# A change to a kernel

A Trainium2 kernel in raw Bass. Each change is traced through the code before it is run; then its result is given, and at the end why.

## The inputs

The reference program's inputs, by name, type and shape:

~~~text
L0_attn_x: float32 [2, 1024, 128]
L0_attn_in_proj_w: float32 [512, 128]
L0_attn_conv_w: float32 [256, 1, 4]
L0_attn_conv_b: float32 [256]
L0_attn_x_proj_w: float32 [96, 256]
L0_attn_dt_proj_w: float32 [256, 64]
L0_attn_dt_proj_b: float32 [256]
L0_attn_A_log: float32 [256, 16]
L0_attn_Dp: float32 [256]
L0_attn_out_proj_w: float32 [128, 256]
L0_ffn_weight: float32 [128, 128]
L0_ffn_bias: float32 [128]
L1_attn_A_log: float32 [16]
L1_attn_B: float32 [16, 128]
L1_attn_C: float32 [128, 16]
L1_attn_D: float32 [128]
L1_attn_W_delta: float32 [128, 128]
L1_attn_b_delta: float32 [128]
L1_ffn_Wr: float32 [128, 8]
L1_ffn_norm_w: float32 [8, 128]
L1_ffn_Wg: float32 [8, 128, 256]
L1_ffn_Wu: float32 [8, 128, 256]
L1_ffn_Wd: float32 [8, 256, 128]
L1_ffn_f_norm: float32 [128]
L1_ffn_fWg: float32 [128, 64]
L1_ffn_fWu: float32 [128, 64]
L1_ffn_fWd: float32 [64, 128]
~~~

## The kernel

This version passes the check below. Parts that the changes do not touch are left out, as marked.

~~~python
from contextlib import ExitStack
import concourse.bass as bass
from concourse import mybir
F32 = mybir.dt.float32
F32R = mybir.dt.float32r
F16 = mybir.dt.float16
BF16 = mybir.dt.bfloat16
F8 = mybir.dt.float8e4
U32 = mybir.dt.uint32
ALU = mybir.AluOpType
ACT = mybir.ActivationFunctionType
AX = mybir.AxisListType
P = 128
BATCH, LENGTH = 2, 1024
TOKENS = BATCH * LENGTH
CHUNK = 512
BLOCKS = CHUNK // P
CHUNKS = TOKENS // CHUNK
PER_BATCH = LENGTH // CHUNK
HALVES = 2
INNER = HALVES * P
STATE = 16
RANK = 64
TAPS = 4
EXPERTS = 8
# ... lines 26 to 28 left out
LN_EPS = 1e-5
RMS_EPS = 1e-6
RING = 3
STEPS = CHUNKS * STATE
# ... lines 33 to 38 stand in the diff
    "out_proj": HALVES * P, "ffn_w": P, "ffn_b": P, "l1_b": STATE, "l1_c": P, "l1_d": 1, "l1_delta": P,
    "l1_delta_b": 1, "l1_a_log": 1, "router": EXPERTS, "norm_w": EXPERTS, "f_norm": 1,
# ... lines 41 to 48 left out
class Marks:
    def __init__(self, sem, names):
        self.sem, self.names = sem, names.split()
        assert len(set(self.names)) == len(self.names)
    def done(self, c, name):
        return c * len(self.names) + self.names.index(name) + 1
def build(nc, x_t, params, w_gate, w_up, w_down, b_dram, weight_dram, out):
    with ExitStack() as ctx:
        def sb(name, shape, dt=F32):
            return ctx.enter_context(nc.sbuf_tensor(name, shape, dt))
        def bank(name):
            return ctx.enter_context(nc.psum_tensor(name, [P, 512], F32))
        def sem(name):
            return ctx.enter_context(nc.semaphore(name))
        par = sb("par", [P, PARAM_COLS])
        def par_of(name):
            a, w = AT[name]
            return par[:, a:a + w]
        ident = par_of("ident")
# ... lines 68 to 80 left out
        l1_rate = sb("l1_rate", [STATE, 1])
# ... lines 82 to 84 left out
        ffn_half = sb("ffn_half", [P, P], F8)
# ... lines 86 to 92 stand in the diff
        hidden = sb("hidden", [P, 2, 2, CHUNK])
        weight_row = sb("weight_row", [P, GROUP, CHUNK])
        acc_t = sb("acc_t", [P, CHUNK])
        x1 = sb("x1", [P, BLOCKS, P])
        acc = acc_t[:, :].rearrange("p (j d) -> p j d", j=BLOCKS)
        hn = x1
# ... lines 99 to 102 left out
        sp_relu = weight_row[:, 0:2, :]
        yg_t = hidden[:, 0, :, :]
        l1_ln = l1_abs = gelu[:, 0, 0, :]
        l1_exp = gelu[:, 0, 1, :]
        l1_relu = gelu[:, 1, 0, :]
        l1_sp = l1_t = gelu[:, 1, 1, :]
        l1_step, l1_decay = gelu[0:STATE, 2, 0, :], gelu[0:STATE, 2, 1, :]
# ... lines 110 to 115 left out
        sp_exp = sb("sp_exp", [P, HALVES, CHUNK])
        sp_ln = sp_abs
        delta = sb("delta", [P, 2, HALVES, CHUNK])
        du = sb("du", [P, 2, HALVES, CHUNK])
        y = sb("y", [P, 2, BLOCKS, INNER])
        b_row = sb("b_row", [P, 2, 2, CHUNK])
        decay = sb("decay", [P, RING, HALVES, CHUNK])
        drive = sb("drive", [P, RING, HALVES, CHUNK])
        state = sb("state", [P, 2, HALVES, CHUNK])
# ... lines 125 to 131 stand in the diff
        x1_q = sb("x1_q", [P, CHUNK], F8)
        ffn_out = sb("ffn_out", [P, BLOCKS, P], F16)
        r2 = x2 = x1_bias
        x2_t = sb("x2_t", [P, CHUNK])
        l1_state = sb("l1_state", [STATE, 2, CHUNK])
        mean_sq = sb("mean_sq", [P, BLOCKS])
        rms = sb("rms", [P, BLOCKS])
        rms_inv = sb("rms_inv", [P, BLOCKS])
        scale3 = sb("scale3", [P, BLOCKS])
        shift3 = sb("shift3", [P, BLOCKS])
        x3 = sb("x3", [P, BLOCKS, P])
# ... lines 143 to 147 left out
        exps = sb("exps", [P, BLOCKS, EXPERTS])
# ... lines 149 to 160 left out
        late = sb("late", [P, BLOCKS, EXPERTS])
        kept = sb("kept", [P, BLOCKS])
        weight0 = sb("weight0", [P, BLOCKS, EXPERTS])
        net_weight = sb("net_weight", [P, BLOCKS, NETS])
        weight, overflow = net_weight[:, :, 0:EXPERTS], net_weight[:, :, EXPERTS]
        weight_t = sb("weight_t", [NETS, CHUNK])
        weight_sum = sb("weight_sum", [P, BLOCKS])
# ... lines 168 to 174 stand in the diff
        ps_pre = bank("ps_pre")
        ps_h = [bank("ps_h0"), bank("ps_h1")]
        ps_g = [bank("ps_g0"), bank("ps_g1")]
        ps_u = [bank("ps_u0"), bank("ps_u1")]
        ps_acc = bank("ps_acc")
        loaded_first = sem("loaded_first")
        loaded_x = [sem(f"loaded_x{c}") for c in range(CHUNKS)]
# ... lines 182 to 185 left out
        stored = sem("stored")
        pool_const = sem("pool_const")
        setup_dve = Marks(sem("setup_dve"), "diag zero skip_diag rate ones clip small_a clip_half half_a "
                          "big small mask diff mix cast before l1_diag side_g side_u")
        setup_act = Marks(sem("setup_act"), "a_exp l1_exp conv0 conv1")
        setup_pe = Marks(sem("setup_pe"), "conv0 conv1")
        split_dve = sem("split_dve")
        pre_pe = Marks(sem("pre_pe"), "conv0 conv1 res0 res1 low crows dt0 dt1 skip0 skip1")
        pre_act = Marks(sem("pre_act"), "u0 u1 gate0 gate1 low crows abs0 relu0 abs1 relu1 exp0 exp1 ln0 ln1 y0 y1")
        pre_dve = Marks(sem("pre_dve"), "t0 a0 b0 t1 a1 b1 delta0 delta1 du0 du1")
        rows_out = sem("rows_out")
        rows_in = [sem(f"rows_in{i}") for i in range(2)]
        decay_act = sem("decay_act")
        drive_pool = sem("drive_pool")
        state_dve = sem("state_dve")
        carry_dve = sem("carry_dve")
# ... lines 202 to 211 stand in the diff
        gelu_act = sem("gelu_act")
        weighted_pool = sem("weighted_pool")
        up_pe = sem("up_pe")
# ... lines 215 to 223 stand in the diff
            return c // PER_BATCH, c % PER_BATCH * CHUNK
        def block_of(ap, j):
# ... lines 226 to 265 stand in the diff
            sp.dma_start(par[:, 0:FIRST_COLS], params[:, 0:FIRST_COLS]).then_inc(loaded_first, 16)
# ... lines 267 to 283 left out
            def pre(c, k):
                if k == 2:
                    after(sp, pre_act, c, "low")
                    if c >= 2:
                        for i in range(2):
                            sp.wait_ge(rows_in[i], 16 * STATE // 4 * (c - 1))
                    sp.dma_start(b_dram[c % 2], low[RANK:RANK + STATE, c % 2, :]).then_inc(rows_out, 16)
            def step(c, n):
                g = c * STATE + n
                if g == 0:
                    pair(0)
# ... lines 295 to 301 stand in the diff
                    sp.dma_start(weight_dram[:, :], weight_t[:, :]).then_inc(weights_out, 16)
            def rows(c, i):
                if i == 0:
                    sp.wait_ge(weights_out, 16 * (c + 1))
                if c or i:
                    sp.wait_ge(weighted_pool, NETS * c + GROUP * i)
                elif i == 0:
                    after(sp, setup_pe, 0, "conv1")
# ... lines 310 to 315 stand in the diff
            run(pre=pre, step=step, tail=tail, rows=rows, fin=fin)
            sp.wait_ge(stored, 16 * CHUNKS)
        @block.tensor
        def _(pe):
            mm, turn = nc.tensor.matmul, nc.tensor.transpose
# ... lines 321 to 393 left out
            def tail(c, k):
                q = c % 2
                b, t0 = tokens(c)
                if k == 0:
                    after(pe, tail_dve, c, "yg")
                    if c:
                        pe.wait_ge(hidden_dve, NETS * c)
                        pe.wait_ge(gelu_act, NETS * c)
                    for h in range(HALVES):
# ... lines 403 to 409 stand in the diff
                        mm(block_of(ps_u[1][:, :], j), x_in[:, b, t:t + P], ident, start=True, stop=False)
# ... lines 411 to 423 left out
                if k == 4:
# ... lines 425 to 429 left out
                    mm(ps_u[0][:, :], par_of("l1_delta"), x2_t[:, :], start=True, stop=True).then_inc(tail_pe.sem, 1)
                    mm(ps_u[1][0:STATE, :], par_of("l1_b"), x2_t[:, :], start=True, stop=True).then_inc(tail_pe.sem, 1)
# ... lines 432 to 455 stand in the diff
                        mm(o, before[:, :], picked[:, j, :], start=True, stop=False)
                        for i in range(j):
# ... lines 458 to 463 stand in the diff
                    last.then_inc(tail_pe.sem, 1)
            def layer_in(banks, kind, e, released):
                for f in range(2):
                    if released:
# ... lines 468 to 471 left out
                return last
            def gate(c, e):
# ... lines 474 to 480 stand in the diff
                        pe.wait_ge(loaded_down, 16)
                else:
                    pe.wait_ge(gelu_act, m)
                if e < EXPERTS:
                    layer_in(ps_g, "wg", e, None).then_inc(gate_pe, 1)
                else:
                    mm(ps_g[0][0:SIDE, :], side_g[:, :], hn_t[:, :], start=True, stop=True).then_inc(gate_pe, 1)
            def up(c, e):
                m = NETS * c + e
                if e:
                    pe.wait_ge(hidden_dve, m)
                else:
                    after(pe, tail_dve, c, "late")
                if e < EXPERTS:
                    layer_in(ps_u, "wu", e, None).then_inc(up_pe, 1)
                else:
                    mm(ps_u[0][0:SIDE, :], side_u[:, :], hn_t[:, :], start=True, stop=True).then_inc(up_pe, 1)
            def down(c, e):
# ... lines 499 to 505 left out
                else:
# ... lines 507 to 512 stand in the diff
                last.then_inc(fin_pe.sem, 1)
# ... lines 514 to 516 left out
        def _(act):
            def do(marks, out_, in_, func, **kw):
                nc.scalar.activation(out_, in_, func, **kw).then_inc(marks.sem, 1)
            def copy(marks, out_, in_, **kw):
# ... lines 521 to 526 stand in the diff
                for h in range(HALVES):
                    after(act, setup_pe, 0, f"conv{h}")
                    copy(setup_act, conv_proj[:, h, :, :], ps_h[h][:, :].rearrange("p (k d) -> p k d", k=TAPS))
            def pre(c, k):
                q = c % 2
                if k == 0:
                    for h in range(HALVES):
                        after(act, pre_pe, c, f"conv{h}")
                        if c and h == 0:
                            after(act, pre_dve, c - 1, "du1")
                            after(act, pre_pe, c - 1, "skip1")
                        do(pre_act, u[:, h, :], ps_pre[:, :], ACT.Silu, bias=conv_b[:, h:h + 1])
                if k == 1:
                    for g in range(2):
                        after(act, pre_pe, c, f"res{g}")
                        if c >= 2 and g == 0:
# ... lines 543 to 548 stand in the diff
                        act.wait_ge(rows_out, 16 * (c - 1))
                    copy(pre_act, low[:, q, :], ps_pre[0:RANK + STATE, :])
                if k == 3:
                    after(act, pre_pe, c, "crows")
                    if c >= 2:
                        act.wait_ge(y_dve, 2 * STATE * (c - 1))
                    copy(pre_act, c_rows[:, q, :, :], ps_pre[:, 0:BLOCKS * STATE].rearrange("p (j n) -> p j n", j=BLOCKS))
                if k == 4:
                    for h in range(HALVES):
                        after(act, pre_pe, c, f"dt{h}")
                        do(pre_act, sp_abs[:, h, :], ps_pre[:, :], ACT.Abs, bias=dt_b[:, h:h + 1])
                        if c and h == 0:
                            after(act, pre_dve, c - 1, "delta1")
                        do(pre_act, sp_relu[:, h, :], ps_pre[:, :], ACT.Relu, bias=dt_b[:, h:h + 1])
                    for h in range(HALVES):
                        after(act, pre_act, c, f"abs{h}")
                        do(pre_act, sp_exp[:, h, :], sp_abs[:, h, :], ACT.Exp, scale=-1.0)
                    for h in range(HALVES):
                        after(act, pre_act, c, f"exp{h}")
                        do(pre_act, sp_ln[:, h, :], sp_exp[:, h, :], ACT.Ln, bias=1.0)
                if k == 5:
                    for g in range(2):
                        after(act, pre_pe, c, f"skip{g}")
                        if c >= 2 and g == 0:
                            after(act, tail_pe, c - 2, "yg1")
                        copy(pre_act, y[:, q, 2 * g:2 * g + 2, :], ps_pre[:, :].rearrange("p (j d) -> p j d", j=2))
            def step(c, n):
# ... lines 576 to 582 left out
# ... lines 583 to 588 stand in the diff
                        act.wait_ge(down_pe, NETS * c)
                    for h in range(HALVES):
# ... lines 591 to 644 stand in the diff
                    copy(tail_act, weight_t[:, :], ps_g[1][0:NETS, :])
            def gate(c, e):
                m = NETS * c + e
                act.wait_ge(gate_pe, m + 1)
                if m >= GROUP:
                    act.wait_ge(hidden_dve, m - GROUP + 1)
                if e < EXPERTS:
                    for f in range(2):
                        last = nc.scalar.activation(gelu[:, m % GROUP, f, :], ps_g[f][:, :], ACT.Gelu)
# ... lines 654 to 676 stand in the diff
                    after(pool, pre_dve, c, "du1")
# ... lines 678 to 680 left out
# ... lines 681 to 704 stand in the diff
                pool.wait_ge(weights_in, 16 * (m // GROUP + 1))
# ... lines 706 to 714 stand in the diff
            def do(marks, ins):
                ins.then_inc(marks.sem, 1)
            def own(marks, c, name):
                dve.wait_ge(marks.sem, marks.done(c, name))
# ... lines 719 to 751 left out
                do(setup_dve, v.tensor_copy(before[:, :], par_of("before")))
# ... lines 753 to 757 left out
            def split(e):
                norm = par_of("norm_w")[:, e:e + 1]
                for i, (kind, loaded) in enumerate((("wg", loaded_gate), ("wu", loaded_up))):
                    dve.wait_ge(loaded, 16)
                    high, low_part = (x[:, e, :] for x in w_in[kind])
                    v.tensor_scalar(high, w_loaded[kind][:, e, :], norm, None, ALU.mult).then_inc(split_dve, 1)
# ... lines 764 to 790 stand in the diff
                    after(dve, pre_act, c, "y1")
                else:
                    dve.wait_ge(y_dve, 2 * g)
                for i in range(2):
                    dve.wait_ge(turned_pe, 2 * g + i + 1)
                    for jj in range(2):
                        j = 2 * i + jj
                        last = v.scalar_tensor_tensor(y[:, c % 2, j, :], ps_h[i][:, jj * INNER:(jj + 1) * INNER],
                                                      c_rows[:, c % 2, j, n:n + 1], y[:, c % 2, j, :], ALU.mult, ALU.add)
                    last.then_inc(y_dve, 1)
            def step(c, n):
                g = c * STATE + n
                first = c % PER_BATCH == 0
                dve.wait_ge(drive_pool, g + 1)
                cc, nn = divmod(g - 2, STATE)
                if g >= 2 and cc % PER_BATCH == 0:
                    dve.wait_ge(carry_dve, (cc // PER_BATCH) * STATE + nn + 1)
                for h in range(HALVES):
                    dve.wait_ge(decay_act, 2 * g + h + 1)
                    if not first:
# ... lines 811 to 825 stand in the diff
                do(marks, last)
                own(marks, c, st)
# ... lines 828 to 836 stand in the diff
                q = c % 2
                if k == 0:
                    dve.wait_ge(y_dve, 2 * STATE * (c + 1))
                    do(tail_dve, v.tensor_tensor(y[:, q, :, :], y[:, q, :, :], res_gate[:, q, :, :], ALU.mult))
# ... lines 841 to 856 stand in the diff
                    own(tail_dve, c, "a")
# ... lines 858 to 864 stand in the diff
                    first = c % PER_BATCH == 0
# ... lines 866 to 887 stand in the diff
                    own(tail_dve, c, "lg")
# ... lines 889 to 894 stand in the diff
# ... lines 895 to 909 left out
                    for pick, i in ((pick1, 0), (pick2, 1)):
                        do(tail_dve, v.tensor_tensor(pick[:, :, :], index,
# ... lines 912 to 918 stand in the diff
                    do(tail_dve, v.scalar_tensor_tensor(late[:, :, :], counts, float(CAPACITY), picked[:, :, :],
# ... lines 920 to 936 left out
            def join(c, e):
# ... lines 938 to 940 left out
                if m >= 2:
                    dve.wait_ge(down_pe, m - 1)
                for f in range(2 if e < EXPERTS else 1):
                    w = P if e < EXPERTS else SIDE
# ... lines 945 to 967 stand in the diff
# ... lines 968 to 1019 left out
~~~

## The check

Each version is built for the chip and then run in the instruction-level simulator with its race detector on. The run must end, and the outputs must be finite and agree with the reference within bounds. A version can fail by a data race, a semaphore race, a deadlock, NaN or inf, wrong values, a read of memory that it has not written, or a refusal by the build. The simulator fills memory that was never written with NaN and refuses most reads of bytes that still belong to an earlier tile. The race detector takes semaphore waits and drains, with what follows from them, as order. Queue order serves between TensorE's matmuls and transposes, except in the row-tile case below; on another engine it does not order a compute instruction's write after an earlier compute instruction's read, whatever the distance. It also counts as data races, when nothing orders them, two engines on one PSUM bank and 32-partition quadrant, reads included; two matmuls from different row tiles of one tiling mode into one bank and quadrant; and two Pool instructions in which different Q7 cores both read or both write the same 16 partitions, the cores being counted from each operand's start partition. A wait on an engine's compute instruction covers its earlier compute instructions. Most reads of SBUF or PSUM bytes last written under another tensor's name are refused, padding included.

## Change 1, to the kernel above

~~~diff
--- before.py
+++ after.py
@@ -33,6 +33,7 @@
 LEAD = 2
 GROUP = 3
 NETS = EXPERTS + 1
+EXP_LN = "natural_log_exp_and_others"
 PARAMS = {
     "ident": P, "conv_w": HALVES * TAPS, "conv_b": HALVES, "dt_b": HALVES, "a_log": HALVES * STATE,
     "skip": HALVES, "in_x": HALVES * P, "in_res": INNER, "x_proj": HALVES * 96, "dt_proj": INNER,
@@ -86,7 +87,7 @@
         ffn_q = sb("ffn_q", [P, P], F16)
         before = sb("before", [P, P], BF16)
         ones = sb("ones", [P, P], BF16)
-        minus_half = sb("minus_half", [P, BLOCKS])
+        eps = sb("eps", [P, 2])
         side_g = sb("side_g", [P, SIDE])
         side_u = sb("side_u", [P, SIDE])
         gelu = sb("gelu", [P, GROUP, 2, CHUNK])
@@ -125,7 +126,7 @@
         carry = sb("carry", [P, HALVES, STATE])
         stats = sb("stats", [P, BLOCKS, 6])
         moments = sb("moments", [P, BLOCKS, 2])
-        var_eps = sb("var_eps", [P, BLOCKS])
+        var_log = sb("var_log", [P, BLOCKS])
         rstd = sb("rstd", [P, BLOCKS])
         shift = sb("shift", [P, BLOCKS])
         x1_bias = sb("x1_bias", [P, BLOCKS, P])
@@ -168,7 +169,7 @@
         x_weight = sb("x_weight", [P, BLOCKS])
         stats4 = sb("stats4", [P, BLOCKS, 6])
         moments4 = sb("moments4", [P, BLOCKS, 2])
-        var_eps4 = sb("var_eps4", [P, BLOCKS])
+        var_log4 = sb("var_log4", [P, BLOCKS])
         rstd4 = sb("rstd4", [P, BLOCKS])
         shift4 = sb("shift4", [P, BLOCKS])
         result = sb("result", [P, BLOCKS, P])
@@ -202,10 +203,11 @@
         turned_pe = sem("turned_pe")
         y_dve = sem("y_dve")
         tail_pe = Marks(sem("tail_pe"), "yg0 yg1 r1 x1t ffn x2t dlt bx mean r3 hnt logits counts wt")
-        tail_act = Marks(sem("tail_act"), "yg0 yg1 x1 x1q ffn x2 x2t abs relu exp ln step decay x3 hn hnt hi exps wt")
+        tail_act = Marks(sem("tail_act"), "yg0 yg1 l1 rstd1 x1 x1q ffn l2 rstd2 x2 x2t abs exp ln relu step decay "
+                         "l3 rstd3 l4 rms hn hnt hi x3 exps wt")
         tail_dve = Marks(sem("tail_dve"), "yg st1 mo1 sh1 r2 st2 mo2 sh2 t a b sp drive scan st3 mo3 vr msq sh3 inv s3 "
                          "f3 lo lg top cen tot tinv probs sort where wf p1 p2 picked late over kept w0 w wsum xw red psum pbef")
-        tail_pool = Marks(sem("tail_pool"), "v1 rstd1 bias v2 rstd2 v3 rstd3 v4 rms")
+        tail_pool = Marks(sem("tail_pool"), "bias")
         weights_out = sem("weights_out")
         weights_in = sem("weights_in")
         gate_pe = sem("gate_pe")
@@ -215,9 +217,8 @@
         hidden_dve = sem("hidden_dve")
         down_pe = sem("down_pe")
         fin_pe = Marks(sem("fin_pe"), "acc")
-        fin_act = Marks(sem("fin_act"), "acc_t result")
+        fin_act = Marks(sem("fin_act"), "acc_t l rstd result")
         fin_dve = Marks(sem("fin_dve"), "acc st mo sh")
-        fin_pool = Marks(sem("fin_pool"), "v rstd")
         def after(eng, marks, c, name):
             eng.wait_ge(marks.sem, marks.done(c, name))
         def tokens(c):
@@ -226,40 +227,44 @@
             return ap[:, j * P:(j + 1) * P]
         def blocks_of(ap):
             return ap.rearrange("p (j d) -> p j d", j=BLOCKS)
-        PRE_PARTS, TAIL_PARTS = 6, 9
-        SLOTS = [("pre", k, k) for k in range(PRE_PARTS)]
-        SLOTS += [("tail", k, 16 + t) for k, t in enumerate((0, 1, 2, 2, 3, 4, 5, 6, 6))]
-        for i in range(NETS // GROUP):
-            at = 16 + 6 + 3 * i
+        PRE, DELTA, DU = (0, 1, 2, 3, 5, 7), 6.5, 8
+        TAIL = (0.5, 2, 2.5, 3.5, 4, 5.5, 6, 6.5, 7, 7, 8, 8.5, 8.5)
+        GATE = (8.5, 11, 13.5)
+        SLOTS = [("pre", k, at) for k, at in enumerate(PRE)] + [("delta", 0, DELTA), ("du", 0, DU)]
+        SLOTS += [("tail", k, STATE + at) for k, at in enumerate(TAIL)]
+        for i, at in enumerate(GATE):
+            at += STATE
             SLOTS += [("rows", i, at - (i > 0))]
-            SLOTS += [("gate", GROUP * i + e, at) for e in range(GROUP)]
-            SLOTS += [("up", GROUP * i + e, at + e) for e in range(GROUP)]
-            SLOTS += [("join", GROUP * i + e, at + e + 1) for e in range(GROUP)]
-            SLOTS += [("down", GROUP * i + e, at + e + 2) for e in range(GROUP)]
-        SLOTS += [("fin", 0, 33)]
-        LAST = 16 * CHUNKS + 18
+            for e in range(GROUP):
+                net, up_at = GROUP * i + e, at + 0.5 + e * 0.8
+                SLOTS += [("gate", net, at), ("up", net, up_at), ("join", net, up_at + 1), ("down", net, up_at + 1.5)]
+        SLOTS += [("fin", 0, 2 * STATE + 1), ("fin", 1, 2 * STATE + 1.5), ("fin", 2, 2 * STATE + 2)]
+        SLOTS = sorted(((kind, k, int(2 * at)) for kind, k, at in SLOTS), key=lambda x: -x[2])
+        HALF_STEPS = 2 * STEPS + max(at for _, _, at in SLOTS) - 2 * STATE + 1
         def run(lead=0, **parts):
-            for k in range(PRE_PARTS):
-                if "pre" in parts:
-                    parts["pre"](0, k)
+            def part(kind, c, k):
+                if kind in parts:
+                    parts[kind](c, k)
+            for kind, k, at in sorted(SLOTS, key=lambda x: x[2]):
+                if at < 2 * STATE and kind in ("pre", "delta", "du"):
+                    part(kind, 0, k)
             for g in range(lead):
-                parts["step"](*divmod(g, STATE))
-            for slot in range(LAST):
-                if "step" in parts and slot + lead < STEPS:
-                    parts["step"](*divmod(slot + lead, STATE))
-                if slot == STEPS and "flush" in parts:
-                    parts["flush"](CHUNKS - 1, 0)
-                for kind, k, at in sorted(SLOTS, key=lambda x: -x[2]):
-                    if at < STATE:
-                        c = slot // STATE + 1 if slot % STATE == at else -1
-                        if not 0 < c < CHUNKS:
-                            continue
-                    elif (slot - at) % STATE == 0 and 0 <= (slot - at) // STATE < CHUNKS:
-                        c = (slot - at) // STATE
-                    else:
-                        continue
-                    if kind in parts:
-                        parts[kind](c, k)
+                part("step", *divmod(g, STATE))
+            for half in range(HALF_STEPS):
+                g = half // 2
+                if half % 2 == 0 and g + lead < STEPS:
+                    part("step", *divmod(g + lead, STATE))
+                if half % 2 and g <= STEPS:
+                    part("finish", *divmod(g, STATE))
+                for kind, k, at in SLOTS:
+                    if kind in ("pre", "delta", "du"):
+                        c = (half - at) // (2 * STATE) + 1
+                        if (half - at) % (2 * STATE) == 0 and 0 < c < CHUNKS:
+                            part(kind, c, k)
+                    elif (half - at) % (2 * STATE) == 0 and 0 <= (half - at) // (2 * STATE) + 1 - 0 <= CHUNKS:
+                        c = (half - at) // (2 * STATE)
+                        if 0 <= c < CHUNKS:
+                            part(kind, c, k)
         block = ctx.enter_context(nc.Block())
         @block.sync
         def _(sp):
@@ -295,7 +300,7 @@
                 if g % 2 == 0 and g + 2 < STEPS:
                     pair(g // 2 + 1)
             def tail(c, k):
-                if k == 8:
+                if k == 12:
                     after(sp, tail_act, c, "wt")
                     if c:
                         sp.wait_ge(weights_in, 16 * (NETS // GROUP) * c)
@@ -310,6 +315,8 @@
                 sp.dma_start(weight_row[:, :, :], weight_dram[None, GROUP * i:GROUP * (i + 1), :]
                              .broadcast_to([P, GROUP, CHUNK])).then_inc(weights_in, 16)
             def fin(c, k):
+                if k < 2:
+                    return
                 after(sp, fin_act, c, "result")
                 sp.dma_start(out[c * CHUNK:(c + 1) * CHUNK, :].rearrange("(j t) d -> t j d", j=BLOCKS),
                              result[:, :, :]).then_inc(stored, 16)
@@ -403,7 +410,6 @@
                         for j in range(BLOCKS):
                             last = turn(block_of((ps_g[0], ps_u[0])[h][:, :], j), y[:, q, j, h * P:(h + 1) * P], ident)
                         last.then_inc(tail_pe.sem, 1)
-                if k == 1:
                     after(pe, tail_act, c, "yg1")
                     for j in range(BLOCKS):
                         t = TAPS - 1 + t0 + j * P
@@ -432,24 +438,24 @@
                 if k == 5:
                     after(pe, tail_dve, c, "sp")
                     mm(ps_g[1][0:STATE, :], mean_w[:, :], l1_sp[:, :], start=True, stop=True).then_inc(tail_pe.sem, 1)
+                if k == 6:
                     after(pe, tail_dve, c, "scan")
                     for j in range(BLOCKS):
                         mm(block_of(ps_g[0][:, :], j), x2_t[:, j * P:(j + 1) * P], l1_diag[:, :], start=True, stop=False)
                         last = mm(block_of(ps_g[0][:, :], j), l1_state[:, q, j * P:(j + 1) * P],
                                   par_of("l1_c")[0:STATE, :], start=False, stop=True)
                     last.then_inc(tail_pe.sem, 1)
-                if k == 6:
+                if k == 9:
                     after(pe, tail_act, c, "hn")
                     for j in range(BLOCKS):
                         last = turn(block_of(ps_u[0][:, :], j), hn[:, j, :], ident)
                     last.then_inc(tail_pe.sem, 1)
-                if k == 7:
                     after(pe, tail_act, c, "hnt")
                     for j in range(BLOCKS):
                         last = mm(ps_g[1][:, j * EXPERTS:(j + 1) * EXPERTS], hn_t[:, j * P:(j + 1) * P],
                                   par_of("router"), start=True, stop=True)
                     last.then_inc(tail_pe.sem, 1)
-                if k == 8:
+                if k == 11:
                     after(pe, tail_dve, c, "picked")
                     for j in range(BLOCKS):
                         o = ps_u[1][:, j * EXPERTS:(j + 1) * EXPERTS]
@@ -458,6 +464,7 @@
                             mm(o, ones[:, :], picked[:, i, :], start=False, stop=False)
                         last = mm(o, ones[:, :], picked_before[:, :], start=False, stop=True)
                     last.then_inc(tail_pe.sem, 1)
+                if k == 12:
                     after(pe, tail_dve, c, "w")
                     for j in range(BLOCKS):
                         last = mm(ps_g[1][0:NETS, j * P:(j + 1) * P], net_weight[:, j, :], ident, start=True, stop=True)
@@ -474,7 +481,7 @@
                 m = NETS * c + e
                 if e == 0:
                     after(pe, tail_dve, c, "lo")
-                    after(pe, tail_act, c, "wt")
+                    after(pe, tail_act, c, "x3")
                     if c == 0:
                         pe.wait_ge(split_dve, 4 * EXPERTS)
                         after(pe, setup_dve, 0, "side_u")
@@ -507,6 +514,8 @@
                     last = mm(ps_acc[:, :], par_of("side_d")[0:SIDE, :], hidden[0:SIDE, m % 2, 0, :], start=False, stop=True)
                 last.then_inc(down_pe, 1)
             def fin(c, k):
+                if k:
+                    return
                 after(pe, fin_act, c, "acc_t")
                 for j in range(BLOCKS):
                     last = turn(block_of(ps_acc[:, :], j), acc_t[:, j * P:(j + 1) * P], ident)
@@ -521,6 +530,7 @@
                 nc.scalar.copy(out_, in_, **kw).then_inc(marks.sem, 1)
             def setup():
                 act.wait_ge(loaded_first, 16)
+                act.wait_ge(pool_const, 3)
                 do(setup_act, decay_rate[:, :, :], par_of("a_log").rearrange("p (h n) -> p h n", h=HALVES), ACT.Exp)
                 act.wait_ge(loaded_rest, 16)
                 do(setup_act, l1_rate[:, :], par_of("l1_a_log")[0:STATE, :], ACT.Exp)
@@ -543,6 +553,7 @@
                             after(act, tail_dve, c - 2, "yg")
                         do(pre_act, res_gate[:, q, 2 * g:2 * g + 2, :],
                            ps_pre[:, :].rearrange("p (j d) -> p j d", j=2), ACT.Silu)
+                    nc.scalar.preload_act_table_set(EXP_LN)
                 if k == 2:
                     after(act, pre_pe, c, "low")
                     if c >= 2:
@@ -583,6 +594,15 @@
                 for h in range(HALVES):
                     nc.scalar.activation(decay[:, g % RING, h, :], delta[:, c % 2, h, :], ACT.Exp,
                                          scale=decay_rate[:, h, n:n + 1]).then_inc(decay_act, 1)
+            def rsqrt(marks, c, log, log_name, in_, eps_, out_):
+                do(marks, log, in_, ACT.Ln, bias=eps_)
+                after(act, marks, c, log_name)
+                do(marks, out_, log, ACT.Exp, scale=-0.5)
+            def normalise(marks, out_, of, scales, shifts):
+                for j in range(BLOCKS):
+                    last = nc.scalar.activation(out_[:, j, :], of(j), ACT.Identity,
+                                                bias=shifts[:, j:j + 1], scale=scales[:, j:j + 1])
+                last.then_inc(marks.sem, 1)
             def tail(c, k):
                 if k == 0:
                     if c:
@@ -591,54 +611,51 @@
                         after(act, tail_pe, c, f"yg{h}")
                         copy(tail_act, yg_t[:, h, :], (ps_g[0], ps_u[0])[h][:, :])
                 if k == 1:
+                    after(act, tail_dve, c, "mo1")
+                    rsqrt(tail_act, c, var_log[:, :], "l1", moments[:, :, 1], eps[:, 0:1], rstd[:, :])
+                if k == 2:
                     after(act, tail_dve, c, "sh1")
-                    for j in range(BLOCKS):
-                        last = nc.scalar.activation(x1[:, j, :], block_of(ps_u[1][:, :], j), ACT.Identity,
-                                                    bias=shift[:, j:j + 1], scale=rstd[:, j:j + 1])
-                    last.then_inc(tail_act.sem, 1)
-                if k == 2:
+                    normalise(tail_act, x1, lambda j: block_of(ps_u[1][:, :], j), rstd, shift)
                     after(act, tail_pe, c, "x1t")
                     copy(tail_act, x1_q[:, :], ps_g[1][:, :], saturate=False)
                     after(act, tail_pe, c, "ffn")
                     copy(tail_act, ffn_out[:, :, :], blocks_of(ps_u[0][:, :]))
                 if k == 3:
+                    after(act, tail_dve, c, "mo2")
+                    rsqrt(tail_act, c, var_log[:, :], "l2", moments[:, :, 1], eps[:, 0:1], rstd[:, :])
+                if k == 4:
                     after(act, tail_dve, c, "sh2")
-                    for j in range(BLOCKS):
-                        last = nc.scalar.activation(x2[:, j, :], r2[:, j, :], ACT.Identity,
-                                                    bias=shift[:, j:j + 1], scale=rstd[:, j:j + 1])
-                    last.then_inc(tail_act.sem, 1)
-                if k == 4:
+                    normalise(tail_act, x2, lambda j: r2[:, j, :], rstd, shift)
                     after(act, tail_pe, c, "x2t")
                     copy(tail_act, x2_t[:, :], ps_g[0][:, :])
                     after(act, tail_pe, c, "dlt")
-                    do(tail_act, l1_abs[:, :], ps_u[0][:, :], ACT.Abs, bias=par_of("l1_delta_b"))
-                    do(tail_act, l1_relu[:, :], ps_u[0][:, :], ACT.Relu, bias=par_of("l1_delta_b"))
+                    do(tail_act, l1_abs, ps_u[0][:, :], ACT.Abs, bias=par_of("l1_delta_b"))
                     after(act, tail_act, c, "abs")
-                    do(tail_act, l1_exp[:, :], l1_abs[:, :], ACT.Exp, scale=-1.0)
+                    do(tail_act, l1_exp, l1_abs, ACT.Exp, scale=-1.0)
                     after(act, tail_act, c, "exp")
-                    do(tail_act, l1_ln[:, :], l1_exp[:, :], ACT.Ln, bias=1.0)
+                    do(tail_act, l1_ln, l1_exp, ACT.Ln, bias=1.0)
+                    do(tail_act, l1_relu, ps_u[0][:, :], ACT.Relu, bias=par_of("l1_delta_b"))
                 if k == 5:
                     after(act, tail_pe, c, "mean")
-                    copy(tail_act, l1_step[:, :], ps_g[1][0:STATE, :])
-                    do(tail_act, l1_decay[:, :], ps_g[1][0:STATE, :], ACT.Exp, scale=l1_rate[:, :])
-                if k == 6:
-                    after(act, tail_dve, c, "sh3")
-                    for j in range(BLOCKS):
-                        last = nc.scalar.activation(x3[:, j, :], block_of(ps_g[0][:, :], j), ACT.Identity,
-                                                    bias=shift[:, j:j + 1], scale=rstd[:, j:j + 1])
-                    last.then_inc(tail_act.sem, 1)
+                    copy(tail_act, l1_step, ps_g[1][0:STATE, :])
+                    do(tail_act, l1_decay, ps_g[1][0:STATE, :], ACT.Exp, scale=l1_rate[:, :])
+                if k == 7:
+                    after(act, tail_dve, c, "mo3")
+                    rsqrt(tail_act, c, var_log[:, :], "l3", moments[:, :, 1], eps[:, 0:1], rstd[:, :])
+                if k == 8:
+                    after(act, tail_dve, c, "msq")
+                    rsqrt(tail_act, c, var_log[:, :], "l4", mean_sq[:, :], eps[:, 1:2], rms[:, :])
+                if k == 9:
                     after(act, tail_dve, c, "f3")
-                    for j in range(BLOCKS):
-                        last = nc.scalar.activation(hn[:, j, :], block_of(ps_g[0][:, :], j), ACT.Identity,
-                                                    bias=shift3[:, j:j + 1], scale=scale3[:, j:j + 1])
-                    last.then_inc(tail_act.sem, 1)
+                    normalise(tail_act, hn, lambda j: block_of(ps_g[0][:, :], j), scale3, shift3)
                     after(act, tail_pe, c, "hnt")
                     copy(tail_act, hn_t[:, :], ps_u[0][:, :])
                     copy(tail_act, hn_parts[0][:, :], ps_u[0][:, :])
-                if k == 7:
+                    normalise(tail_act, x3, lambda j: block_of(ps_g[0][:, :], j), rstd, shift)
+                if k == 10:
                     after(act, tail_dve, c, "cen")
                     do(tail_act, exps[:, :, :], centred[:, :, :], ACT.Exp)
-                if k == 8:
+                if k == 12:
                     after(act, tail_pe, c, "wt")
                     if c:
                         act.wait_ge(weights_out, 16 * c)
@@ -654,23 +671,27 @@
                 else:
                     last = nc.scalar.activation(gelu[0:SIDE, m % GROUP, 0, :], ps_g[0][0:SIDE, :], ACT.Gelu)
                 last.then_inc(gelu_act, 1)
+                if e % GROUP == GROUP - 1:
+                    nc.scalar.preload_act_table_set(EXP_LN)
             def fin(c, k):
-                act.wait_ge(down_pe, NETS * (c + 1))
-                copy(fin_act, acc_t[:, :], ps_acc[:, :])
-                after(act, fin_dve, c, "sh")
-                if c:
-                    act.wait_ge(stored, 16 * c)
-                for j in range(BLOCKS):
-                    last = nc.scalar.activation(result[:, j, :], acc[:, j, :], ACT.Identity,
-                                                bias=shift4[:, j:j + 1], scale=rstd4[:, j:j + 1])
-                last.then_inc(fin_act.sem, 1)
+                if k == 0:
+                    act.wait_ge(down_pe, NETS * (c + 1))
+                    copy(fin_act, acc_t[:, :], ps_acc[:, :])
+                if k == 1:
+                    after(act, fin_dve, c, "mo")
+                    rsqrt(fin_act, c, var_log4[:, :], "l", moments4[:, :, 1], eps[:, 0:1], rstd4[:, :])
+                if k == 2:
+                    after(act, fin_dve, c, "sh")
+                    if c:
+                        act.wait_ge(stored, 16 * c)
+                    normalise(fin_act, result, lambda j: acc[:, j, :], rstd4, shift4)
             setup()
             run(lead=LEAD, pre=pre, step=step, tail=tail, gate=gate, fin=fin)
         @block.gpsimd
         def _(pool):
-            nc.gpsimd.memset(minus_half[:, :], -0.5).then_inc(pool_const, 1)
+            nc.gpsimd.memset(eps[:, 0:1], LN_EPS).then_inc(pool_const, 1)
             nc.gpsimd.memset(mean_w[:, :], 1.0 / P).then_inc(pool_const, 1)
-            pool.wait_ge(pool_const, 2)
+            nc.gpsimd.memset(eps[:, 1:2], RMS_EPS).then_inc(pool_const, 1)
             def step(c, n):
                 g = c * STATE + n
                 if n == 0:
@@ -681,24 +702,12 @@
                 nc.gpsimd.tensor_tensor(drive[:, g % RING, :, :], du[:, c % 2, :, :],
                                         b_row[:, g // 2 % 2, n % 2:n % 2 + 1, :].broadcast_to([P, HALVES, CHUNK]),
                                         ALU.mult).then_inc(drive_pool, 1)
-            def rsqrt(marks, c, v, in_, eps, in_name, in_marks, out_, scratch):
-                after(pool, in_marks, c, in_name)
-                nc.gpsimd.tensor_scalar(scratch[:, :], in_, 1.0, eps, ALU.mult, ALU.add).then_inc(marks.sem, 1)
-                after(pool, marks, c, v)
-                nc.gpsimd.tensor_tensor(out_, scratch[:, :], minus_half[:, :], ALU.pow).then_inc(marks.sem, 1)
             def tail(c, k):
-                if k == 1:
-                    rsqrt(tail_pool, c, "v1", moments[:, :, 1], LN_EPS, "mo1", tail_dve, rstd[:, :], var_eps)
                 if k == 2:
                     after(pool, tail_act, c, "x1")
                     nc.gpsimd.tensor_tensor(x1_bias[:, :, :], x1[:, :, :],
                                             par_of("ffn_b")[:, None, :].broadcast_to([P, BLOCKS, P]),
                                             ALU.add).then_inc(tail_pool.sem, 1)
-                if k == 3:
-                    rsqrt(tail_pool, c, "v2", moments[:, :, 1], LN_EPS, "mo2", tail_dve, rstd[:, :], var_eps)
-                if k == 6:
-                    rsqrt(tail_pool, c, "v3", moments[:, :, 1], LN_EPS, "mo3", tail_dve, rstd[:, :], var_eps)
-                    rsqrt(tail_pool, c, "v4", mean_sq[:, :], RMS_EPS, "msq", tail_dve, rms[:, :], var_eps)
             def gate(c, e):
                 m = NETS * c + e
                 pool.wait_ge(gelu_act, m + 1)
@@ -706,9 +715,7 @@
                 part = gelu[:, m % GROUP, :, :] if e < EXPERTS else gelu[0:SIDE, m % GROUP, 0:1, :]
                 row = weight_row[0:part.shape[0], m % GROUP:m % GROUP + 1, :]
                 nc.gpsimd.tensor_tensor(part, part, row.broadcast_to(list(part.shape)), ALU.mult).then_inc(weighted_pool, 1)
-            def fin(c, k):
-                rsqrt(fin_pool, c, "v", moments4[:, :, 1], LN_EPS, "mo", fin_dve, rstd4[:, :], var_eps4)
-            run(step=step, tail=tail, up=gate, fin=fin)
+            run(step=step, tail=tail, up=gate)
         @block.vector
         def _(dve):
             v = nc.vector
@@ -764,27 +771,27 @@
                     dve.wait_ge(split_dve, 4 * e + 2 * i + 1)
                     v.scalar_tensor_tensor(low_part, w_loaded[kind][:, e, :], norm, high, ALU.mult,
                                            ALU.subtract).then_inc(split_dve, 1)
-            def pre(c, k):
+            def make_delta(c, k):
                 q = c % 2
-                if k == 4:
-                    after(dve, pre_act, c, "ln1")
-                    if c >= 2:
-                        dve.wait_ge(decay_act, 2 * STATE * (c - 1))
-                    for h in range(HALVES):
-                        do(pre_dve, v.tensor_scalar(delta[:, q, h, :], sp_exp[:, h, :], 1.0, -1.0, ALU.add, ALU.add))
-                        own(pre_dve, c, f"t{h}")
-                        do(pre_dve, v.tensor_tensor(delta[:, q, h, :], sp_ln[:, h, :], delta[:, q, h, :], ALU.subtract))
-                        own(pre_dve, c, f"a{h}")
-                        do(pre_dve, v.tensor_tensor(delta[:, q, h, :], delta[:, q, h, :], sp_exp[:, h, :], ALU.add))
-                    for h in range(HALVES):
-                        own(pre_dve, c, f"b{h}")
-                        do(pre_dve, v.tensor_tensor(delta[:, q, h, :], delta[:, q, h, :], sp_relu[:, h, :], ALU.add))
-                if k == 5:
-                    if c >= 2:
-                        dve.wait_ge(drive_pool, STATE * (c - 1))
-                    for h in range(HALVES):
-                        own(pre_dve, c, f"delta{h}")
-                        do(pre_dve, v.tensor_tensor(du[:, q, h, :], delta[:, q, h, :], u[:, h, :], ALU.mult))
+                after(dve, pre_act, c, "ln1")
+                if c >= 2:
+                    dve.wait_ge(decay_act, 2 * STATE * (c - 1))
+                for h in range(HALVES):
+                    do(pre_dve, v.tensor_scalar(delta[:, q, h, :], sp_exp[:, h, :], 1.0, -1.0, ALU.add, ALU.add))
+                    own(pre_dve, c, f"t{h}")
+                    do(pre_dve, v.tensor_tensor(delta[:, q, h, :], sp_ln[:, h, :], delta[:, q, h, :], ALU.subtract))
+                    own(pre_dve, c, f"a{h}")
+                    do(pre_dve, v.tensor_tensor(delta[:, q, h, :], delta[:, q, h, :], sp_exp[:, h, :], ALU.add))
+                for h in range(HALVES):
+                    own(pre_dve, c, f"b{h}")
+                    do(pre_dve, v.tensor_tensor(delta[:, q, h, :], delta[:, q, h, :], sp_relu[:, h, :], ALU.add))
+            def make_du(c, k):
+                q = c % 2
+                if c >= 2:
+                    dve.wait_ge(drive_pool, STATE * (c - 1))
+                for h in range(HALVES):
+                    own(pre_dve, c, f"delta{h}")
+                    do(pre_dve, v.tensor_tensor(du[:, q, h, :], delta[:, q, h, :], u[:, h, :], ALU.mult))
             def add_y(g):
                 c, n = divmod(g, STATE)
                 if n == 0:
@@ -811,15 +818,15 @@
                         dve.wait_ge(carry_dve, (c // PER_BATCH) * STATE + n + 1)
                     v.tensor_tensor_scan(state[:, g % 2, h, :], decay[:, g % RING, h, :], drive[:, g % RING, h, :],
                                          0.0 if first else carry[:, h, n:n + 1], ALU.mult, ALU.add).then_inc(state_dve, 1)
+            def finish(c, n):
+                g = c * STATE + n
                 if g:
                     add_y(g - 1)
                 if c == 0 and n % 2 == 0:
                     split(n // 2)
-                if first:
+                if c < CHUNKS and c % PER_BATCH == 0:
                     dve.wait_ge(state_dve, 2 * g + 2)
                     v.tensor_copy(carry[:, :, n:n + 1], state[:, g % 2, :, CHUNK - 1:CHUNK]).then_inc(carry_dve, 1)
-            def flush(c, k):
-                add_y(STEPS - 1)
             def layer_norm_stats(marks, c, of, st, mo):
                 for j in range(BLOCKS):
                     last = v.bn_stats(stats[:, j, :], of(j))
@@ -828,9 +835,9 @@
                 for j in range(BLOCKS):
                     last = v.bn_aggr(moments[:, j, :], stats[:, j, :])
                 do(marks, last)
-            def layer_norm_shift(marks, pool_marks, c, r, sh):
-                after(dve, pool_marks, c, r)
-                do(marks, v.scalar_tensor_tensor(shift[:, :], moments[:, :, 0], -1.0, rstd[:, :], ALU.mult, ALU.mult))
+            def layer_norm_shift(marks, act_marks, c, r, means, scales, shifts):
+                after(dve, act_marks, c, r)
+                do(marks, v.scalar_tensor_tensor(shifts[:, :], means, -1.0, scales[:, :], ALU.mult, ALU.mult))
             def each(ap):
                 return ap[:, :, None].broadcast_to([P, BLOCKS, EXPERTS])
             def tail(c, k):
@@ -841,16 +848,18 @@
                 if k == 1:
                     after(dve, tail_pe, c, "r1")
                     layer_norm_stats(tail_dve, c, lambda j: block_of(ps_u[1][:, :], j), "st1", "mo1")
-                    layer_norm_shift(tail_dve, tail_pool, c, "rstd1", "sh1")
+                if k == 2:
+                    layer_norm_shift(tail_dve, tail_act, c, "rstd1", moments[:, :, 0], rstd, shift)
                 if k == 3:
                     after(dve, tail_act, c, "ffn")
                     after(dve, tail_pool, c, "bias")
                     do(tail_dve, v.tensor_tensor(r2[:, :, :], ffn_out[:, :, :], x1_bias[:, :, :], ALU.add))
                     own(tail_dve, c, "r2")
                     layer_norm_stats(tail_dve, c, lambda j: r2[:, j, :], "st2", "mo2")
-                    layer_norm_shift(tail_dve, tail_pool, c, "rstd2", "sh2")
                 if k == 4:
-                    after(dve, tail_act, c, "ln")
+                    layer_norm_shift(tail_dve, tail_act, c, "rstd2", moments[:, :, 0], rstd, shift)
+                if k == 5:
+                    after(dve, tail_act, c, "relu")
                     do(tail_dve, v.tensor_scalar(l1_t[:, :], l1_exp[:, :], 1.0, -1.0, ALU.add, ALU.add))
                     own(tail_dve, c, "t")
                     do(tail_dve, v.tensor_tensor(l1_t[:, :], l1_ln[:, :], l1_t[:, :], ALU.subtract))
@@ -858,7 +867,7 @@
                     do(tail_dve, v.tensor_tensor(l1_t[:, :], l1_t[:, :], l1_exp[:, :], ALU.add))
                     own(tail_dve, c, "b")
                     do(tail_dve, v.tensor_tensor(l1_sp[:, :], l1_t[:, :], l1_relu[:, :], ALU.add))
-                if k == 5:
+                if k == 6:
                     after(dve, tail_act, c, "decay")
                     do(tail_dve, v.tensor_tensor(l1_drive[:, :], l1_step[:, :], ps_u[1][0:STATE, :], ALU.mult))
                     own(tail_dve, c, "drive")
@@ -866,22 +875,24 @@
                     do(tail_dve, v.tensor_tensor_scan(l1_state[:, q, :], l1_decay[:, :], l1_drive[:, :],
                                                       0.0 if first else l1_state[:, 1 - q, CHUNK - 1:CHUNK],
                                                       ALU.mult, ALU.add))
-                if k == 6:
+                if k == 7:
                     after(dve, tail_pe, c, "r3")
                     layer_norm_stats(tail_dve, c, lambda j: block_of(ps_g[0][:, :], j), "st3", "mo3")
-                    after(dve, tail_pool, c, "rstd3")
+                if k == 8:
+                    after(dve, tail_act, c, "rstd3")
                     do(tail_dve, v.tensor_tensor(mean_sq[:, :], moments[:, :, 1], rstd[:, :], ALU.mult))
                     own(tail_dve, c, "vr")
                     do(tail_dve, v.tensor_tensor(mean_sq[:, :], mean_sq[:, :], rstd[:, :], ALU.mult))
                     do(tail_dve, v.scalar_tensor_tensor(shift[:, :], moments[:, :, 0], -1.0, rstd[:, :], ALU.mult, ALU.mult))
-                    after(dve, tail_pool, c, "rms")
+                if k == 9:
+                    after(dve, tail_act, c, "rms")
                     own(tail_dve, c, "sh3")
                     do(tail_dve, v.scalar_tensor_tensor(rms_inv[:, :], mean_sq[:, :], RMS_EPS, rms[:, :], ALU.add, ALU.mult))
                     do(tail_dve, v.tensor_tensor(scale3[:, :], rstd[:, :], rms[:, :], ALU.mult))
                     do(tail_dve, v.tensor_tensor(shift3[:, :], shift[:, :], rms[:, :], ALU.mult))
+                if k == 10:
                     after(dve, tail_act, c, "hi")
                     do(tail_dve, v.tensor_tensor(hn_parts[1][:, :], ps_u[0][:, :], hn_parts[0][:, :], ALU.subtract))
-                if k == 7:
                     after(dve, tail_pe, c, "logits")
                     do(tail_dve, v.tensor_tensor(logits[:, :, :], ps_g[1][:, 0:BLOCKS * EXPERTS].rearrange(
                         "p (j e) -> p j e", j=BLOCKS), each(rms_inv), ALU.mult))
@@ -889,6 +900,7 @@
                     do(tail_dve, v.tensor_reduce(top[:, :], logits[:, :, :], AX.X, ALU.max))
                     own(tail_dve, c, "top")
                     do(tail_dve, v.tensor_tensor(centred[:, :, :], logits[:, :, :], each(top), ALU.subtract))
+                if k == 11:
                     after(dve, tail_act, c, "exps")
                     do(tail_dve, v.tensor_reduce(total[:, :], exps[:, :, :], AX.X, ALU.add))
                     own(tail_dve, c, "tot")
@@ -912,7 +924,7 @@
                                                      where_f[:, :, i:i + 1].broadcast_to([P, BLOCKS, EXPERTS]), ALU.is_equal))
                     own(tail_dve, c, "p2")
                     do(tail_dve, v.tensor_tensor(picked[:, :, :], pick1[:, :, :], pick2[:, :, :], ALU.add))
-                if k == 8:
+                if k == 12:
                     after(dve, tail_pe, c, "counts")
                     own(tail_dve, c, "picked")
                     counts = ps_u[1][:, 0:BLOCKS * EXPERTS].rearrange("p (j e) -> p j e", j=BLOCKS)
@@ -945,23 +957,24 @@
                     last = v.tensor_tensor(hidden[0:w, m % 2, f, :], gelu[0:w, m % GROUP, f, :], ps_u[f][0:w, :], ALU.mult)
                 last.then_inc(hidden_dve, 1)
             def fin(c, k):
-                after(dve, fin_pe, c, "acc")
-                for j in range(BLOCKS):
-                    last = v.scalar_tensor_tensor(acc[:, j, :], x3[:, j, :], x_weight[:, j:j + 1],
-                                                  block_of(ps_acc[:, :], j), ALU.mult, ALU.add)
-                do(fin_dve, last)
-                own(fin_dve, c, "acc")
-                for j in range(BLOCKS):
-                    last = v.bn_stats(stats4[:, j, :], acc[:, j, :])
-                do(fin_dve, last)
-                own(fin_dve, c, "st")
-                for j in range(BLOCKS):
-                    last = v.bn_aggr(moments4[:, j, :], stats4[:, j, :])
-                do(fin_dve, last)
-                after(dve, fin_pool, c, "rstd")
-                do(fin_dve, v.scalar_tensor_tensor(shift4[:, :], moments4[:, :, 0], -1.0, rstd4[:, :], ALU.mult, ALU.mult))
+                if k == 1:
+                    after(dve, fin_pe, c, "acc")
+                    for j in range(BLOCKS):
+                        last = v.scalar_tensor_tensor(acc[:, j, :], x3[:, j, :], x_weight[:, j:j + 1],
+                                                      block_of(ps_acc[:, :], j), ALU.mult, ALU.add)
+                    do(fin_dve, last)
+                    own(fin_dve, c, "acc")
+                    for j in range(BLOCKS):
+                        last = v.bn_stats(stats4[:, j, :], acc[:, j, :])
+                    do(fin_dve, last)
+                    own(fin_dve, c, "st")
+                    for j in range(BLOCKS):
+                        last = v.bn_aggr(moments4[:, j, :], stats4[:, j, :])
+                    do(fin_dve, last)
+                if k == 2:
+                    layer_norm_shift(fin_dve, fin_act, c, "rstd", moments4[:, :, 0], rstd4, shift4)
             setup()
-            run(pre=pre, step=step, tail=tail, join=join, fin=fin, flush=flush)
+            run(delta=make_delta, du=make_du, step=step, finish=finish, tail=tail, join=join, fin=fin)
 def kernel(**inputs):
     import numpy as np
     import concourse.bacc as bacc
~~~

### Trace

1. Hunks in order.
 - `EXP_LN` added; `minus_half` becomes `eps [P, 2]`; `var_eps`/`var_eps4` become `var_log`/`var_log4`.
 - Marks: `tail_act` gains `l1 rstd1 l2 rstd2 l3 rstd3 l4 rms`, `relu` moves after `ln`, `x3` moves after `hi`; `tail_pool` keeps `bias`; `fin_act` gains `l rstd`.
 - Scheduler: half steps, 13 tail parts, new `delta`, `du`, `finish`, three `fin` parts.
 - SP: `wt` store at k 12, result store at k 2.
 - PE: old tail k 1 merged into k 0; later parts renumbered; gate waits `x3` instead of `wt`.
 - ACT: setup waits `pool_const` 3; `rsqrt` by Ln and Exp; `normalise`; table preloads; x3 after `hi`.
 - Pool: pow code removed, one more memset.
 - DVE: pre split into `make_delta`/`make_du`; step split into `step`/`finish`; tail and fin renumbered.

2. Does the ACT order match `tail_act`? Calls give yg0 yg1 | l1 rstd1 | x1 x1q ffn | l2 rstd2 | x2 x2t abs exp ln relu | step decay | l3 rstd3 | l4 rms | hn hnt hi x3 | exps | wt. This equals the name string, 26 marks. DVE gives vr msq sh3 | inv s3 f3 | lo lg top cen, again as listed.

3. Are `eps` and `mean_w` written before use? Pool increments `pool_const` after eps column 0, `mean_w` and eps column 1. ACT waits for 3 before any Ln. `mean_w` is still the second memset. `rsqrt` takes a [P, 1] bias and runs over [P, 4]; the Trainium skill (ScalarE: Activation LUTs) allows per-partition bias and puts exp and ln in one set.

4. Is `var_log` rewritten under a reader? l2 follows a wait on `mo2`, and an earlier ACT wait on `sh1` needed DVE to see `rstd1`, so the first Exp is over. l3 follows `sh2`. l4 follows `msq`, after DVE's `rstd3` wait. l1 of the next chunk follows the `f3` wait, hence `rms`. Closed.

5. Does the late x3 read a changed `rstd` or `shift`? Next writer of `rstd` is rstd1(c+1), after an own wait on l1(c+1), whose count includes x3(c). sh1(c+1) waits for rstd1(c+1). Closed. DVE's fin read of `x3` follows `acc`, then `acc_t`, a later ACT instruction. Closed.

6. `finish` by hand: g = 0 does the split and carry copy. At half 3, g = 1, `add_y(0)`. At half 129, g = 64 gives c = 4, n = 0: `add_y(63)`, with split and carry excluded by `c == 0` and `c < CHUNKS`. Scan g reuses `state[g % 2]` after finish(g-1) has waited for the turns of g-2. Fin k 2 for c = 3 falls at half 96 + 68 = 164, and `HALF_STEPS` is 128 + 68 - 32 + 1 = 165. Complete.

7. PE gate, chunk 0. TAIL[11] and TAIL[12] are 8.5, so `at` = 2 * 24.5 = 49; GATE[0] is also 49. The sort is stable and tail entries were added first: at half 49 PE runs tail(0,11), tail(0,12), gate(0,0). Tail 12 ends with `mm(ps_g[1][0:NETS, ...], net_weight[:, j, :], ident, ...)` and increments for `wt`.

8. Who reads that bank? ACT tail 12: `after(act, tail_pe, c, "wt")`, then `copy(tail_act, weight_t[:, :], ps_g[1][0:NETS, :])`. Who writes next? `layer_in(ps_g, "wg", e, None)` loops `for f in range(2)`, and ACT's gate reads `ps_g[f]` for both f, so the second half goes to ps_g[1].

9. Does any wait hold gate(0,0) behind the ACT copy? It waits for `lo` (before the copy), `x3` (mark 24 of 26; the copy is mark 26), `split_dve` 32, `side_u` and `loaded_down`. Splits finished at half 29. `released` is None. PE's own tail 12 wait on `w` is a DVE mark preceding the copy. The removed `wt` wait was the only edge. ACT may read partitions 0-8 of ps_g[1] while TensorE writes that bank and quadrant. The Trainium skill's PSUM page calls this same bank × quadrant collision a hardware error, and queue order on PE says nothing about ACT. This is unordered for every chunk, starting at chunk 0.

10. Merged PE tail 0. It now contains `after(pe, tail_act, c, "yg1")` directly after the turns. ACT tail 0 opens with `if c: act.wait_ge(down_pe, NETS * c)`. For net 8: at = 29.5, up_at = 29.5 + 0.5 + 1.6 = 31.6, join 32.6 gives 65, down 33.1 gives 66. Tail(1,0) is at half 32 + 33 = 65.

11. At half 65 PE has run down for nets 0 to 7 (net 7: 32.3 gives 64), so `down_pe` = 8. PE then blocks on yg1 of chunk 1; ACT needs `down_pe` = 9; down(0,8) is behind PE's blocked wait. This is a cycle, provided execution gets to chunk 1's tail. The old schedule had down at slot 32 sorted before tail 0 at the same slot, with the yg1 wait a slot later.

12. Remaining places. `sp_relu` over `weight_row`: ACT's fin wait on all downs precedes the next write. relu after `ln` reads ps_u[0], next written at tail 9 after `hn`. DVE's hi subtraction follows the ACT `hi` mark, and x3 reads ps_g[0], another bank. Result buffers: fin k 2 waits for `stored`. All closed.

13. Two faults stand. The ps_g[1] conflict lies at half 49 of chunk 0, with no edge under any timing; the wait cycle lies at half 65, in chunk 1. The race should be met first, unless something detects the cycle before the run or races are reported only after it ends. The forecast is a data race on ps_g[1] between PE's first gate and ACT's copy of the weights, with the deadlock as the second candidate.

Verdict before the run: it fails with a data race (chance of passing: 3 in 100).

### Result

The version failed with a data race.

~~~text
PsumBankConflict: PSUM bank conflict (core 0): Activation READ(ps_g1) and the earlier PE WRITE(ps_g1) both use PSUM bank 4, partitions 0-31, and nothing orders them: the earlier instruction is PE instruction #379 and engine Activation is only synchronized with PE instructions through #373.
Prior Instruction I-694 :  PE Matmult out=[dt.float32@ps_g1_set:[[512, 128], [1, 512]]] in=[dt.float32r@hn_part0_set:[[512, 128], [1, 512]], dt.float32r@wg1_set+128:[[2048, 128], [1, 128]]] start_tensor_calc=False stop_tensor_calc=True tile_size=(128, 128) tile_position=(0, 0)  update:S[gate_pe]++1
Current Instruction I-2259 : ACT TensorCopy wait:S[tail_pe]>=14 out=[dt.float32@weight_t_set:[[512, 9], [1, 512]]] in=[dt.float32@ps_g1_set:[[512, 9], [1, 512]]]  update:S[tail_act]++1
  F
~~~

## Trying a fix

Step 9 names the race: I-694 writes `ps_g1` as PE #379, I-2259 reads it knowing PE only through #373. The gate must wait for `wt` again. Steps 10 and 11 also found the later cycle; tail 0 moves to half 66, behind down(0,8).

~~~diff
--- before.py
+++ after.py
@@ -229,5 +229,5 @@
             return ap.rearrange("p (j d) -> p j d", j=BLOCKS)
         PRE, DELTA, DU = (0, 1, 2, 3, 5, 7), 6.5, 8
-        TAIL = (0.5, 2, 2.5, 3.5, 4, 5.5, 6, 6.5, 7, 7, 8, 8.5, 8.5)
+        TAIL = (1, 2, 2.5, 3.5, 4, 5.5, 6, 6.5, 7, 7, 8, 8.5, 8.5)
         GATE = (8.5, 11, 13.5)
         SLOTS = [("pre", k, at) for k, at in enumerate(PRE)] + [("delta", 0, DELTA), ("du", 0, DU)]
@@ -482,5 +482,5 @@
                 if e == 0:
                     after(pe, tail_dve, c, "lo")
-                    after(pe, tail_act, c, "x3")
+                    after(pe, tail_act, c, "wt")
                     if c == 0:
                         pe.wait_ge(split_dve, 4 * EXPERTS)
~~~

`wt` is ACT's last tail mark, so it also covers `x3`; PE issues its own `wt` matmuls before waiting. At half 66 the descending sort gives down(0,8), fin(0,0), tail(1,0), so `down_pe` reaches 9 before PE waits for `yg1`. Tail 1 still follows at half 68. The remaining risk is another ordering fault, in left-out lines or in the new half-step schedule, that the first race hid. Chance of passing: 80 in 100.

The patched version passed the check.

The pass confirms that the two edits together satisfy the check; the patched version was not run on a chip. The `wt` edit cures the race but gives up the overlap of each chunk's first gate with the weight copy. "The gate must wait" is too strong: weights in a bank that the gate does not write would do, provided that the next writer of that bank waits for the copy. The `TAIL` edit was not tested alone; returning the `yg1` wait to PE's tail 1 is another place for it.

## Why change 1 failed

The deciding rule is one engine at a time per PSUM bank and 32-partition quadrant, reads included. It comes from the check and the Trainium skill's page on PSUM. Before the change, `after(pe, tail_act, c, "wt")` protected these lines. A chip could be harmed: if the two accesses meet, that page reports collision errors and wrong read data, and a late copy would read gate values.

The wait cycle has its own rule: an engine may not block on a signal whose producer waits for an instruction that stands later in the blocked engine's own queue. The failing version ended before reaching it, so it was not run, but the printed lines support it.

The trace in hindsight. Step 9 decided it: the gate's remaining waits all precede the copy, and the removed `wt` wait was the edge.

Step 2 is false in "26 marks": the `tail_act` names number 27. Step 9 repeats it in "mark 24 of 26; the copy is mark 26": x3 is mark 25 and the copy mark 27 of 27. The order, and so the finding, is unchanged.

The half steps recount correctly: 49 for tail 12 and gate 0, 65 for tail(1, 0), 66 for down of net 8, 165 for `HALF_STEPS`. The result settles which fault is met first. The deadlock of steps 10 and 11 stays not run; in the patched version tail(1, 0) falls at 66, sorted behind down of net 8.

To carry over. When a wait on a later mark is replaced by one on an earlier mark, list every access between the two marks and check that the next conflicting access on another engine is still ordered after each, by some wait. Between compute instructions of two engines, in SBUF a conflict needs shared bytes and a write; in PSUM any two accesses to one bank and quadrant conflict, reads included.
